# A change to a kernel

A Trainium2 kernel in Tile. Each change is traced through the code before it is run; then its result is given, and at the end why.

## The inputs

The reference program's inputs, by name, type and shape:

~~~text
L0_attn_x: float32 [1, 2048, 512]
L0_attn_ln1_g: float32 [512]
L0_attn_ln1_b: float32 [512]
L0_attn_ln2_g: float32 [512]
L0_attn_ln2_b: float32 [512]
L0_attn_tm_decay: float32 [512]
L0_attn_tm_first: float32 [512]
L0_attn_tm_mk: float32 [1, 1, 512]
L0_attn_tm_mv: float32 [1, 1, 512]
L0_attn_tm_mr: float32 [1, 1, 512]
L0_attn_Wk: float32 [512, 512]
L0_attn_Wv: float32 [512, 512]
L0_attn_Wr: float32 [512, 512]
L0_attn_Wo: float32 [512, 512]
L0_attn_cm_mk: float32 [1, 1, 512]
L0_attn_cm_mr: float32 [1, 1, 512]
L0_attn_Wkey: float32 [2048, 512]
L0_attn_Wval: float32 [512, 2048]
L0_attn_Wcr: float32 [512, 512]
L0_ffn_w_gate_up: float32 [4096, 512]
L0_ffn_w_down: float32 [512, 2048]
~~~

## The kernel

This version passes the check below.

~~~python
from collections import deque
from contextlib import ExitStack
import concourse.bass as bass
import concourse.tile as tile
from concourse import mybir
from concourse._compat import with_exitstack
from concourse.masks import make_identity
F32 = mybir.dt.float32
AF = mybir.ActivationFunctionType
ALU = mybir.AluOpType
I32 = mybir.dt.int32
SYNC = mybir.DependencyInfo(mybir.DependencyClass.Sync, mybir.DependencyReason.SCHED_ONLY)
P = 128
H = 512
NC = H // P
TB = 512
NT = TB // P
HB = TB // 2
EPS = 1e-5
PLAIN = 2
WAIT = 5
STEP = 1.72
SHARE = 0.88
WARM = 44
PP0 = -1e38
LN1G, LN1B, LN2G, LN2B, FIRST, MK, MV, MR, CK, CR = range(10)
NVEC = 10
WK, WV, WR, WO, WCR = range(5)
WKEY = 5
WVAL = 9
WG = 13
WU = 17
WDN = 21
NW = 25
A11, A12, A22, A21, S1, S2, S3, S4 = range(8)
B11, B12, B21, B22, T1, T2, T4 = range(7)
T3 = B12
@with_exitstack
def rwkv_ffn_kernel(
    ctx: ExitStack,
    tc: tile.TileContext,
    x: bass.AP,
    vecs: bass.AP,
    w: bass.AP,
    out: bass.AP,
):
    nc = tc.nc
    ntok = x.shape[0]
    NB = ntok // TB
    x_t = x.rearrange("(b t p) h -> b p t h", t=NT, p=P)
    out_t = out.rearrange("(b t p) h -> b p t h", t=NT, p=P)
    const = ctx.enter_context(tc.tile_pool(name="const", bufs=1))
    wring = ctx.enter_context(tc.tile_pool(name="wring", bufs=12))
    tokp = ctx.enter_context(tc.tile_pool(name="tokp", bufs=5))
    htp = ctx.enter_context(tc.tile_pool(name="htp", bufs=2))
    opp = ctx.enter_context(tc.tile_pool(name="opp", bufs=3))
    qp = ctx.enter_context(tc.tile_pool(name="qp", bufs=36))
    prep = ctx.enter_context(tc.tile_pool(name="prep", bufs=6))
    small = ctx.enter_context(tc.tile_pool(name="small", bufs=3))
    ps = ctx.enter_context(tc.tile_pool(name="ps", bufs=8, space=bass.MemoryType.PSUM))
    dram = ctx.enter_context(tc.tile_pool(name="dram", bufs=1, space=bass.MemoryType.DRAM))
    def q_tile(name):
        return qp.tile([P, 2, HB], F32, tag="q", name=name)
    def tok_tile(name):
        return tokp.tile([P, NT, H], F32, tag="tok", name=name)
    def bank():
        return ps.tile([P, 2, HB], F32, tag="ps", name="ps")
    sums = [
        dram.tile([4, P, 2, HB], F32, tag=f"sum{n}", name=f"sum{n}") for n in range(NW)
    ]
    latest = []
    def paced(load):
        if latest:
            tc.add_manual_dep(load.ins, latest[0], SYNC, reason="pace")
    def raw_quarters(n, eng):
        raw = []
        for k in range(4):
            t = wring.tile([P, 2, HB], F32, tag="w", name="w")
            eng.dma_start(t, w[n, k])
            raw.append(t)
        return raw
    def prepare(n, pool):
        raw = []
        for k in range(4):
            tag = "q" if pool is qp else "raw"
            t = pool.tile([P, 2, HB], F32, tag=tag, name=tag)
            paced(nc.gpsimd.dma_start(t, w[n, k]))
            raw.append(t)
        yield 1
        a11, a12, a22, a21 = raw
        for k, o, i0, i1, op in (
            (0, a22, a21, a22, ALU.add),
            (2, a21, a11, a21, ALU.subtract),
            (1, a11, a22, a11, ALU.subtract),
            (3, a12, a12, a11, ALU.subtract),
        ):
            tt(o, i0, i1, op)
            nc.gpsimd.dma_start(sums[n][k], o)
            yield
    def weight(n, q):
        if q >= 4:
            need_sums(n)
        t = wring.tile([P, 2, HB], F32, tag="w", name="w")
        nc.sync.dma_start(t, w[n, q] if q < 4 else sums[n][q - 4])
        return t
    def load_x(b, queues=None):
        t = tok_tile("x")
        for k in range(NT):
            eng = queues[k] if queues else nc.sync
            paced(eng.dma_start(t[:, k, :], x_t[b][:, k, :]))
        return t
    spent = [0.0]
    slack = [0.0]
    put_off = deque()
    background = deque()
    def cost(n, fixed=0.135, per=0.00107):
        spent[0] += max(0.17, fixed + per * n)
    def later(fn, ticks=1):
        put_off.append([ticks - 1, fn])
    def flush():
        while put_off:
            put_off.popleft()[1]()
    def run_one(wait):
        ready, gen, name = background[0]
        if ready is not None and not ready():
            assert not wait, name
            return False
        try:
            r = next(gen)
        except StopIteration:
            background.popleft()
            finished.add(name)
            return True
        return wait or r is None
    finished = set()
    preps = deque()
    credit = [0.0, 0.0]
    def prep_one():
        item = preps[0]
        if item[1] > 0:
            return False
        try:
            if next(item[2]) is not None:
                item[1] = WAIT
        except StopIteration:
            preps.popleft()
            finished.add(("sums", item[0]))
            if len(preps) > 1 and item[3] > 1:
                begin(preps[1])
            elif preps:
                begin(preps[0])
        return True
    def begin(item):
        if not item[4]:
            item[4] = True
            next(item[2])
            item[1] = WAIT
    def prepare_all(ns, pool, depth):
        empty = not preps
        for n in ns:
            preps.append([n, 0, prepare(n, pool), depth, False])
        if empty:
            for item in list(preps)[:depth]:
                begin(item)
    def need_sums(n):
        while ("sums", n) not in finished:
            begin(preps[0])
            preps[0][1] = 0
            prep_one()
    def due():
        for item in put_off:
            item[0] -= 1
        while put_off and put_off[0][0] < 0:
            put_off.popleft()[1]()
    def tick(length=STEP):
        for item in preps:
            item[1] -= 1
        slack[0] = max(min(slack[0] + SHARE * length - spent[0], 2.5), -2.5)
        spent[0] = 0.0
        credit[0] = min(credit[0] + credit[1], 2.0)
        while slack[0] > 0 and (background or preps):
            go = False
            if preps and credit[0] >= 1 and prep_one():
                credit[0] -= 1
                go = True
            elif background:
                go = run_one(False)
            slack[0] -= spent[0]
            spent[0] = 0.0
            if not go:
                break
    def push(name, gen, ready=None):
        background.append((ready, gen, name))
    def urgent(name, gen):
        background.appendleft((None, gen, name))
    def need(name):
        while name not in finished:
            run_one(True)
        slack[0] = min(slack[0], 0.0)
        spent[0] = 0.0
    vec = const.tile([P, NVEC, NC], F32, name="vec")
    nc.scalar.dma_start(vec, vecs)
    xin = {0: load_x(0, (nc.sync, nc.scalar, nc.sync, nc.scalar))}
    first = {WK: raw_quarters(WK, nc.sync)}
    first[WR] = raw_quarters(WR, nc.scalar)
    first[WV] = raw_quarters(WV, nc.sync)
    ident = const.tile([P, P], F32, name="ident")
    make_identity(nc, ident)
    warm = const.tile([P, 1], F32, name="warm")
    nc.vector.memset(warm, 0.0)
    nc.scalar.activation(warm, warm, AF.Exp)
    pt = ps.tile([P, 2, HB], F32, tag="ps", name="warm")
    for _ in range(WARM):
        nc.tensor.transpose(pt[:, 0, 0:P], ident, ident)
    onem = const.tile([P, 5, NC], F32, name="onem")
    nfirst = const.tile([P, NC], F32, name="nfirst")
    def constants():
        nc.vector.tensor_scalar(onem, vec[:, MK : CR + 1, :], -1.0, 1.0, ALU.mult, ALU.add)
        nc.vector.tensor_scalar(nfirst, vec[:, FIRST, :], -1.0, PP0, ALU.mult, ALU.add)
    carry = {}
    for s in "ab":
        carry[s] = const.tile([P, NC, 1], F32, name=f"carry_{s}")
        nc.vector.memset(carry[s], 0.0)
    def vcol(row, c):
        return vec[:, row, c : c + 1]
    def size(ap):
        n = 1
        for d in ap.shape[1:]:
            n *= d
        return n
    def tt(out, a, b, op):
        nc.vector.tensor_tensor(out, a, b, op)
        cost(size(out))
    def ts(out, *args):
        nc.vector.tensor_scalar(out, *args)
        cost(size(out), 0.1, 0.00085)
    def stt(out, *args):
        nc.vector.scalar_tensor_tensor(out, *args)
        cost(size(out))
    def moments(src, mv):
        for t in range(NT):
            st = small.tile([P, 6], F32, tag="st", name="st")
            nc.vector.bn_stats(st, src[:, t, :])
            nc.vector.bn_aggr(mv[:, t, :], st)
            cost(512)
            cost(0)
            yield
    def rsqrt(v, y, n):
        a = small.tile([P, n], F32, tag=f"a{n}", name="a")
        yi = y.bitcast(I32)
        ts(yi, v.bitcast(I32), 1, None, ALU.logical_shift_right)
        ts(yi, yi, -1.0, float(0x5F3759DF), ALU.mult, ALU.add)
        yield
        for _ in range(3):
            stt(a, y, -0.5, y, ALU.mult, ALU.mult)
            tt(a, a, v, ALU.mult)
            stt(y, a, 1.5, y, ALU.add, ALU.mult)
            yield
    def scaled(src, dst, mv, rstd):
        for t in range(NT):
            ts(
                dst[:, t, :],
                src[:, t, :],
                mv[:, t, 0:1],
                rstd[:, t : t + 1],
                ALU.subtract,
                ALU.mult,
            )
            yield
    def transposed(h, evacuate):
        for c in range(NC):
            pt = bank()
            flat = pt.rearrange("p a b -> p (a b)")
            for t in range(NT):
                nc.tensor.transpose(
                    flat[:, t * P : (t + 1) * P], h[:, t, c * P : (c + 1) * P], ident
                )
            evacuate(c, flat)
            spent[0] += 0.4
            yield
    def shifted_norm(s, h, hT, g, b, then=None):
        nc.vector.tensor_copy(hT[:, :, 0:1], carry[s])
        cost(0)
        def evacuate(c, pt):
            nc.scalar.activation(
                hT[:, c, 1:], pt, AF.Identity, bias=vcol(b, c), scale=vcol(g, c)
            )
            if then is not None:
                then(c)
        yield from transposed(h, evacuate)
        yield 1
        nc.vector.tensor_copy(carry[s], hT[:, :, TB : TB + 1])
        cost(0)
    def sums_of(B):
        for o, i0, i1 in (T1, B12, B11), (T2, B22, T1), (T4, B21, T2), (T3, B22, B12):
            tt(B[o], B[i0], B[i1], ALU.subtract)
            yield
    live_ops = [0]
    def op_free():
        return live_ops[0] < 3
    def op_tile(name):
        assert op_free(), name
        live_ops[0] += 1
        m = opp.tile([P, 7, 2, HB], F32, tag="op", name=name)
        return m, [m[:, k] for k in range(7)]
    def op_done():
        live_ops[0] -= 1
    def mix(key, hT, row, plain=False, at_once=False):
        m, B = op_tile("mix")
        ops[key] = B
        def dst(c):
            k = c // 2
            return m[:, 2 * k : 2 * k + 2, c % 2, :]
        def shifted(c):
            nc.scalar.activation(
                dst(c),
                hT[:, c, 0:TB].rearrange("p (j t) -> p j t", j=2),
                AF.Copy,
                scale=onem[:, row - MK, c : c + 1],
            )
        def mixed(c):
            stt(
                dst(c),
                hT[:, c, 1:].rearrange("p (j t) -> p j t", j=2),
                vcol(row, c),
                dst(c),
                ALU.mult,
                ALU.add,
            )
        if at_once:
            return lambda c: (shifted(c), mixed(c))
        return mix_steps(B, shifted, mixed, plain)
    def mix_steps(B, shifted, mixed, plain):
        shifted(0)
        shifted(1)
        yield 1
        for c in range(NC):
            mixed(c)
            if c + 2 < NC:
                shifted(c + 2)
            yield
        if not plain:
            yield from sums_of(B)
    held = []
    def release():
        while held:
            held.pop(0)()
            tick()
    def pop_held():
        if held:
            held.pop(0)()
            tick()
    def unit(weights, Bs, sink, by_token, done=None, free=None, final=False):
        acc, tmp = {}, {}
        last = len(weights) - 1
        def product(z, a, b, first, between=None):
            if first:
                acc[z] = bank()
            pz = acc[z]
            wt = [weight(n, a) for n in weights]
            for g, wg in enumerate(wt):
                act = Bs[g][b]
                for m in range(2):
                    for k in range(2):
                        lo = slice(m * P, (m + 1) * P)
                        lhsT = act[:, k, lo] if by_token else wg[:, k, lo]
                        rhs = wg[:, k, :] if by_token else act[:, k, :]
                        mm = nc.tensor.matmul(
                            pz[:, m, :],
                            lhsT=lhsT,
                            rhs=rhs,
                            start=first and g == 0 and m == 0 and k == 0,
                            stop=g == last and k == 1,
                            skip_group_check=True,
                        )
                latest[:] = [mm.ins.name]
                due()
                if g < last:
                    tick()
                    if between is not None and g > 0:
                        between()
        def snapshot(name):
            tmp[name] = q_tile(name)
            nc.scalar.copy(tmp[name], acc["z"])
        def add(z, name):
            tt(tmp[name], acc[z], tmp[name], ALU.add)
        def step1():
            product("z", A11, B11, True, pop_held)
            snapshot("s1")
        def step2():
            product("v", A12, B21, True)
            add("v", "s1")
            sink(0, 0, tmp["s1"])
        def step3():
            product("z", S2, T2, False)
            snapshot("u2")
        def step4():
            product("x", S4, B22, True)
        def step5():
            product("z", S1, T1, False)
            snapshot("u4")
            def rest():
                add("x", "u4b")
                sink(0, 1, tmp["u4b"])
            def both():
                tt(tmp["u2"], tmp["u2"], tmp["u4"], ALU.subtract)
                tmp["u4b"] = tmp["u4"]
                rest()
            later(both, 1)
        def step6():
            product("z", S3, T3, False)
            sink(1, 1, acc["z"])
        def step7():
            if final:
                sink(1, 0, tmp["u2"])
                product("z", A22, T4, False)
                sink(1, 0, acc["z"], True)
                return
            product("z", A22, T4, False)
            add("z", "u2")
            sink(1, 0, tmp["u2"])
            if free is not None:
                free()
            if done is not None:
                later(done, 2)
        order = (step1, step2, None, step3, step4, None, step5)
        if last > 0:
            order = (step1, step4, step3, step2, step5)
        for s in order:
            if s is None:
                pop_held()
            else:
                s()
                tick()
        held.extend((step6, step7))
    def plain_unit(n, B, sink, by_token, done=None, free=None, chunks_first=False):
        wq = first.pop(n, None) or raw_quarters(n, nc.sync)
        acc = {}
        quads = [(i, j) for i in range(2) for j in range(2)]
        if chunks_first:
            order = [(kc, [q]) for kc in range(NC) for q in quads]
        else:
            order = [(kc, [q]) for q in quads for kc in range(NC)]
        for kc, qs in order:
            kb, k = divmod(kc, 2)
            for i, j in qs:
                if kc == 0:
                    acc[i, j] = bank()
                act = B[(B11, B12, B21, B22)[2 * kb + j]]
                wg = wq[(A11, A12, A21, A22)[2 * i + kb]]
                for m in range(2):
                    lo = slice(m * P, (m + 1) * P)
                    mm = nc.tensor.matmul(
                        acc[i, j][:, m, :],
                        lhsT=act[:, k, lo] if by_token else wg[:, k, lo],
                        rhs=wg[:, k, :] if by_token else act[:, k, :],
                        start=kc == 0 and m == 0,
                        stop=kc == NC - 1,
                        skip_group_check=True,
                    )
                latest[:] = [mm.ins.name]
                if kc % 2 == 1:
                    due()
                if kc == NC - 1:
                    sink(i, j, acc[i, j])
                if kc % 2 == 1:
                    tick()
        if free is not None:
            free()
        if done is not None:
            later(done, 2)
    def product_of(b, n, name, sink, by_token, done=None, free=op_done):
        if (b, name) not in ops:
            flush()
        need((b, name))
        B = ops.pop((b, name))
        if b < PLAIN and n <= WO:
            plain_unit(n, B, sink, by_token, done, free, b == 0 and name == "k")
        else:
            unit([n], [B], sink, by_token, done, free)
    x1s, ops, hTs = {}, {}, {}
    def residual(b, xb, mv, rstd):
        shift = small.tile([P, NT], F32, tag="shift", name="shift")
        tt(shift, mv[:, :, 0], rstd, ALU.mult)
        ts(shift, shift, -1.0, None, ALU.mult)
        x1 = tok_tile("x1")
        x1s[b] = x1
        for t in range(NT):
            nc.scalar.activation(
                x1[:, t, :],
                xb[:, t, :],
                AF.Identity,
                bias=shift[:, t : t + 1],
                scale=rstd[:, t : t + 1],
            )
            spent[0] += 0.4
            yield
    def time_norm(b):
        xb = xin.pop(b)
        mv = small.tile([P, NT, 2], F32, tag="mv", name="mv")
        yield from moments(xb, mv)
        var = small.tile([P, 2 * NT], F32, tag="var2", name="var2")
        ts(var[:, :NT], mv[:, :, 1], EPS, None, ALU.add)
        ts(var[:, NT:], mv[:, :, 1], 1.0 + EPS, EPS * EPS, ALU.mult, ALU.add)
        two = small.tile([P, 2 * NT], F32, tag="two", name="two")
        yield from rsqrt(var, two, 2 * NT)
        rstd, both = two[:, :NT], two[:, NT:]
        h = tok_tile("h")
        yield from scaled(xb, h, mv, both)
        hT = htp.tile([P, NC, TB + 1], F32, tag="hT", name="hT_a")
        hTs[b, "a"] = hT
        tails[b] = residual(b, xb, mv, rstd)
        if b == 0:
            constants()
            then = mix((0, "k"), hT, MK, True, True)
            finished.add((0, "k"))
            yield from shifted_norm("a", h, hT, LN1G, LN1B, then)
        else:
            yield 1
            yield from shifted_norm("a", h, hT, LN1G, LN1B)
    tails = {}
    def push_residual(b):
        def run():
            yield from tails.pop(b)
        push(("x1", b), run())
    def time_mix(b, name):
        row = {"k": MK, "r": MR, "v": MV}[name]
        yield from mix((b, name), hTs[b, "a"], row, b < PLAIN)
    def push_mix(b, name, gen):
        push((b, name), gen, op_free)
    qs = {}
    def k_unit(b):
        q = qs[b] = {}
        def sink(i, j, c):
            r = q_tile("r")
            for o in range(2):
                n = 2 * i + o
                nc.scalar.activation(
                    r[:, o, :], c[:, o, :], AF.Relu, bias=nfirst[:, n : n + 1], scale=-1.0
                )
            e = q_tile("e")
            q[i, j] = e
            nc.scalar.activation(e, r, AF.Exp, scale=-1.0)
            nc.scalar.activation(r, r, AF.Exp)
            later(lambda: stt(e, e, 0.5, r, ALU.mult, ALU.mult), 2)
        product_of(b, WK, "k", sink, False)
    def r_unit(b):
        q = qs[b]
        def sink(i, j, c):
            sg = q_tile("sg")
            nc.scalar.activation(sg, c, AF.Tanh, scale=0.5)
            later(lambda: stt(q[i, j], sg, 1.0, q[i, j], ALU.add, ALU.mult), 1)
        product_of(b, WR, "r", sink, False)
    def hidden_sums(key, q, plain=False):
        B = {B11: q[0, 0], B12: q[0, 1], B21: q[1, 0], B22: q[1, 1]}
        ops[key] = B
        if plain:
            finished.add(key)
        else:
            for t in (T1, T2, T4):
                B[t] = q_tile("t")
            urgent(key, sums_of(B))
    def v_unit(b):
        q = qs[b]
        def sink(i, j, c):
            tt(q[i, j], c, q[i, j], ALU.mult)
        def done():
            hidden_sums((b, "g"), q, b < PLAIN)
        product_of(b, WV, "v", sink, False, done)
    def block_view(t, i, j):
        return t[:, 2 * j : 2 * j + 2, i * HB : (i + 1) * HB]
    def out_unit(b):
        need(("x1", b))
        def sink(i, j, c):
            v = block_view(x1s[b], i, j)
            tt(v, c, v, ALU.add)
        product_of(b, WO, "g", sink, True, free=None)
    gates = {}
    def channel_norm(b):
        x1 = x1s[b]
        mv = small.tile([P, NT, 2], F32, tag="mv", name="mv")
        yield from moments(x1, mv)
        var = small.tile([P, NT], F32, tag="var", name="var")
        ts(var, mv[:, :, 1], EPS, None, ALU.add)
        rstd = small.tile([P, NT], F32, tag="rstd", name="rstd")
        yield from rsqrt(var, rstd, NT)
        h = tok_tile("h")
        yield from scaled(x1, h, mv, rstd)
        hT = htp.tile([P, NC, TB + 1], F32, tag="hT", name="hT_b")
        hTs[b, "b"] = hT
        yield 1
        yield from shifted_norm("b", h, hT, LN2G, LN2B)
    def channel_mix(b, name):
        yield from mix((b, name), hTs[b, "b"], {"cr": CR, "ck": CK}[name])
    def gate_unit(b):
        def sink(i, j, c):
            s = q_tile("sr")
            nc.scalar.activation(s, c, AF.Tanh, scale=0.5)
            gates[b, i, j] = s
        product_of(b, WCR, "cr", sink, True)
    def up_unit(b, g):
        s = {}
        def sink(i, j, c):
            t = q_tile("s")
            nc.scalar.activation(t, c, AF.Silu)
            s[i, j] = t
        unit(
            [WKEY + g],
            [ops[b, "ck"]],
            sink,
            False,
            lambda: hidden_sums((b, g), s),
            op_done if g == 3 else None,
        )
    resid = [dram.tile([P, NT, H], F32, tag=f"res{b}", name=f"res{b}") for b in range(NB)]
    class Lazy:
        def __init__(self, key):
            self.key = key
        def __getitem__(self, b):
            while self.key not in ops:
                assert put_off, self.key
                flush()
            if b in (T1, T2, T3, T4):
                while self.key not in finished:
                    run_one(True)
            return ops[self.key][b]
    def down_unit(b):
        def sink(i, j, c):
            s = gates.pop((b, i, j))
            stt(s, s, 1.0, c, ALU.add, ALU.mult)
            v = block_view(x1s[b], i, j)
            stt(v, s, 0.5, v, ALU.mult, ALU.add)
        def done():
            nc.sync.dma_start(resid[b], x1s.pop(b))
        unit([WVAL + g for g in range(4)], [Lazy((b, g)) for g in range(4)], sink, True, done)
    rs = {}
    loads = {}
    def load_resid(b):
        r = tok_tile("resid")
        paced(nc.sync.dma_start(r, resid[b]))
        loads[b] = r, load_x(b)
    def ffn_in(b):
        r, xr = loads.pop(b)
        for t in range(NT):
            tt(r[:, t, :], r[:, t, :], xr[:, t, :], ALU.add)
            yield
        rs[b] = r
        mv = small.tile([P, NT, 2], F32, tag="mv", name="mv")
        yield from moments(r, mv)
        var = small.tile([P, NT], F32, tag="var", name="var")
        ts(var, mv[:, :, 1], EPS, None, ALU.add)
        rstd = small.tile([P, NT], F32, tag="rstd", name="rstd")
        yield from rsqrt(var, rstd, NT)
        z = tok_tile("z")
        yield from scaled(r, z, mv, rstd)
        m, B = op_tile("zT")
        ops[b, "z"] = B
        yield 1
        def evacuate(c, pt):
            k = c // 2
            nc.scalar.copy(
                m[:, 2 * k : 2 * k + 2, c % 2, :], pt.rearrange("p (j t) -> p j t", j=2)
            )
        yield from transposed(z, evacuate)
        yield 1
        yield from sums_of(B)
    gated = {}
    def ffn_gate(b, g):
        s = gated[b, g] = {}
        def sink(i, j, c):
            t = q_tile("s")
            nc.scalar.activation(t, c, AF.Silu)
            s[i, j] = t
        unit([WG + g], [ops[b, "z"]], sink, False)
    def ffn_up(b, g):
        s = gated.pop((b, g))
        def sink(i, j, c):
            tt(s[i, j], c, s[i, j], ALU.mult)
        unit(
            [WU + g],
            [ops[b, "z"]],
            sink,
            False,
            lambda: hidden_sums((b, "f", g), s),
            op_done if g == 3 else None,
        )
    def ffn_down(b):
        final = b == NB - 1
        def sink(i, j, c, last=False):
            v = block_view(rs[b], i, j)
            tt(v, c, v, ALU.add)
            if final and (i, j) == (1, 0) and not last:
                return
            eng = nc.sync if final else nc.gpsimd
            eng.dma_start(
                out_t[b][:, 2 * j : 2 * j + 2, i * HB : (i + 1) * HB],
                rs[b][:, 2 * j : 2 * j + 2, i * HB : (i + 1) * HB],
            )
        unit(
            [WDN + g for g in range(4)],
            [Lazy((b, "f", g)) for g in range(4)],
            sink,
            True,
            final=final,
        )
    early = [WCR] + [WKEY + g for g in range(4)] + [WVAL + g for g in range(4)]
    late = [n + g for g in range(4) for n in (WG, WU)] + [WDN + g for g in range(4)]
    ctx.enter_context(
        tc.manual_schedule(
            engines={mybir.EngineType.PE, mybir.EngineType.DVE, mybir.EngineType.Activation}
        )
    )
    push("norm0", time_norm(0))
    need("norm0")
    for n in "rv":
        push_mix(0, n, time_mix(0, n))
    push_residual(0)
    credit[1] = 0.5
    k_unit(0)
    prepare_all(early, qp, 2)
    xin[1] = load_x(1)
    push("norm1", time_norm(1))
    for n in "krv":
        push_mix(1, n, time_mix(1, n))
    push_residual(1)
    r_unit(0)
    v_unit(0)
    k_unit(1)
    out_unit(0)
    push("normb0", channel_norm(0))
    push_mix(0, "cr", channel_mix(0, "cr"))
    push_mix(0, "ck", channel_mix(0, "ck"))
    r_unit(1)
    v_unit(1)
    prepare_all((WK, WR, WV, WO), prep, 1)
    for b in range(NB):
        nxt = b + 2 < NB
        if nxt:
            xin[b + 2] = load_x(b + 2)
        if b == NB - 1:
            load_resid(0)
        gate_unit(b)
        if b + 1 < NB:
            out_unit(b + 1)
        need((b, "ck"))
        if nxt:
            push(f"norm{b + 2}", time_norm(b + 2))
        for g in range(4):
            up_unit(b, g)
            if b == 1 and g == 0:
                prepare_all(late, prep, 1)
                credit[1] = 0.33
            if g == 0:
                if nxt:
                    push_mix(b + 2, "k", time_mix(b + 2, "k"))
                    push_residual(b + 2)
                    push_mix(b + 2, "r", time_mix(b + 2, "r"))
                if b + 1 < NB:
                    push(f"normb{b + 1}", channel_norm(b + 1))
                if nxt:
                    push_mix(b + 2, "v", time_mix(b + 2, "v"))
                if b + 1 < NB:
                    push_mix(b + 1, "cr", channel_mix(b + 1, "cr"))
                    push_mix(b + 1, "ck", channel_mix(b + 1, "ck"))
        if b == NB - 1:
            push(("ffn", 0), ffn_in(0), op_free)
        down_unit(b)
        if nxt:
            for n, u in (("k", k_unit), ("r", r_unit), ("v", v_unit)):
                u(b + 2)
    for b in range(NB):
        for g in range(4):
            if b == 0 or g > 0:
                need(("ffn", b))
                ffn_gate(b, g)
            if g == 0 and b + 1 < NB:
                load_resid(b + 1)
            ffn_up(b, g)
            if g == 1 and b + 1 < NB:
                push(("ffn", b + 1), ffn_in(b + 1), op_free)
        if b + 1 < NB:
            need(("ffn", b + 1))
            ffn_gate(b + 1, 0)
        ffn_down(b)
    release()
    flush()
def _layout(inputs):
    import numpy as np
    def get(name):
        return np.asarray(inputs["L0_" + name])
    x = np.ascontiguousarray(get("attn_x").reshape(-1, H))
    names = ["ln1_g", "ln1_b", "ln2_g", "ln2_b", "tm_first", "tm_mk", "tm_mv", "tm_mr", "cm_mk", "cm_mr"]
    vecs = np.stack([get("attn_" + n).reshape(NC, P).T for n in names], axis=1)
    gu = get("ffn_w_gate_up")
    half = gu.shape[0] // 2
    gate, up = gu[:half], gu[half:]
    key, val, down = get("attn_Wkey"), get("attn_Wval"), get("ffn_w_down")
    blocks = [get("attn_" + n) for n in ("Wk", "Wv", "Wr", "Wo", "Wcr")]
    blocks += [key[j * H : (j + 1) * H] for j in range(4)]
    blocks += [val[:, j * H : (j + 1) * H] for j in range(4)]
    blocks += [gate[j * H : (j + 1) * H] for j in range(4)]
    blocks += [up[j * H : (j + 1) * H] for j in range(4)]
    blocks += [down[:, j * H : (j + 1) * H] for j in range(4)]
    def quarter(m, i, j):
        q = m[i * HB : (i + 1) * HB, j * HB : (j + 1) * HB]
        return q.T.reshape(2, P, HB).transpose(1, 0, 2)
    w = np.stack(
        [
            np.stack([quarter(m, i, j) for i, j in ((0, 0), (0, 1), (1, 1), (1, 0))])
            for m in blocks
        ]
    )
    return {"x": x, "vecs": np.ascontiguousarray(vecs), "w": np.ascontiguousarray(w)}
def kernel(**inputs):
    import concourse.bacc as bacc
    from concourse.bass_utils import run_bass_kernel_spmd
    shape = tuple(inputs["L0_attn_x"].shape)
    nc = bacc.Bacc("TRN2", target_bir_lowering=False, num_devices=1)
    arrays, args = {}, []
    for name, a in _layout(inputs).items():
        arrays[f"in_{name}"] = a
        args.append(
            nc.dram_tensor(f"in_{name}", a.shape, mybir.dt.from_np(a.dtype), kind="ExternalInput").ap()
        )
    o = nc.dram_tensor("out_0", arrays["in_x"].shape, F32, kind="ExternalOutput").ap()
    with tile.TileContext(nc) as tc:
        rwkv_ffn_kernel(tc, *args, o)
    r = run_bass_kernel_spmd(nc, [arrays], core_ids=[0])
    return r.results[0]["out_0"].reshape(shape)
~~~

## The check

Each version is built for the chip and then run in the instruction-level simulator with its race detector on. The run must end, and the outputs must be finite and agree with the reference within bounds. A version can fail by a data race, a semaphore race, a deadlock, NaN or inf, wrong values, a read of memory that it has not written, or a refusal by the build. The simulator fills memory that was never written with NaN and refuses most reads of bytes that still belong to an earlier tile. Tile gives a tile its slot at its first write; tiles of one tag take their slots in the order in which the code first writes them, while other ready work may be reordered; a deadlock over slots is found when the kernel is built. The race detector takes semaphore waits and drains, with what follows from them, as order. Queue order serves between TensorE's matmuls and transposes, except in the row-tile case below; on another engine it does not order a compute instruction's write after an earlier compute instruction's read, whatever the distance. It also counts as data races, when nothing orders them, two engines on one PSUM bank and 32-partition quadrant, reads included; two matmuls from different row tiles of one tiling mode into one bank and quadrant; and two Pool instructions in which different Q7 cores both read or both write the same 16 partitions, the cores being counted from each operand's start partition. A wait on an engine's compute instruction covers its earlier compute instructions. Most reads of SBUF or PSUM bytes last written under another tensor's name are refused, padding included.

## Change 1, to the kernel above

~~~diff
--- before.py
+++ after.py
@@ -120,18 +120,28 @@
     def flush():
         while put_off:
             put_off.popleft()[1]()
+    def step(item, wait):
+        try:
+            r = next(item[1])
+        except StopIteration:
+            background.remove(item)
+            finished.add(item[2])
+            return True
+        return True if wait or r is None else None
     def run_one(wait):
-        ready, gen, name = background[0]
-        if ready is not None and not ready():
-            assert not wait, name
-            return False
-        try:
-            r = next(gen)
-        except StopIteration:
-            background.popleft()
-            finished.add(name)
-            return True
-        return wait or r is None
+        blocked = False
+        assert background or not wait
+        for item in list(background)[:3]:
+            ready = item[0]
+            if ready is not None and not item[3]:
+                if blocked or not ready():
+                    assert not wait, item[2]
+                    blocked = True
+                    continue
+                item[3] = True
+            if step(item, wait):
+                return True
+        return False
     finished = set()
     preps = deque()
     credit = [0.0, 0.0]
@@ -190,9 +200,9 @@
             if not go:
                 break
     def push(name, gen, ready=None):
-        background.append((ready, gen, name))
+        background.append([ready, gen, name, False])
     def urgent(name, gen):
-        background.appendleft((None, gen, name))
+        background.appendleft([None, gen, name, False])
     def need(name):
         while name not in finished:
             run_one(True)
@@ -238,7 +248,7 @@
         nc.vector.scalar_tensor_tensor(out, *args)
         cost(size(out))
     def moments(src, mv):
-        for t in range(NT):
+        for t in range(src.shape[1]):
             st = small.tile([P, 6], F32, tag="st", name="st")
             nc.vector.bn_stats(st, src[:, t, :])
             nc.vector.bn_aggr(mv[:, t, :], st)
@@ -278,15 +288,13 @@
             evacuate(c, flat)
             spent[0] += 0.4
             yield
-    def shifted_norm(s, h, hT, g, b, then=None):
+    def shifted_norm(s, h, hT, g, b):
         nc.vector.tensor_copy(hT[:, :, 0:1], carry[s])
         cost(0)
         def evacuate(c, pt):
             nc.scalar.activation(
                 hT[:, c, 1:], pt, AF.Identity, bias=vcol(b, c), scale=vcol(g, c)
             )
-            if then is not None:
-                then(c)
         yield from transposed(h, evacuate)
         yield 1
         nc.vector.tensor_copy(carry[s], hT[:, :, TB : TB + 1])
@@ -302,11 +310,12 @@
         assert op_free(), name
         live_ops[0] += 1
         m = opp.tile([P, 7, 2, HB], F32, tag="op", name=name)
-        return m, [m[:, k] for k in range(7)]
+        return m, {k: m[:, k] for k in range(7)}
     def op_done():
         live_ops[0] -= 1
-    def mix(key, hT, row, plain=False, at_once=False):
+    def mix(key, hT, row, plain=False):
         m, B = op_tile("mix")
+        B["key"] = key
         ops[key] = B
         def dst(c):
             k = c // 2
@@ -327,10 +336,6 @@
                 ALU.mult,
                 ALU.add,
             )
-        if at_once:
-            return lambda c: (shifted(c), mixed(c))
-        return mix_steps(B, shifted, mixed, plain)
-    def mix_steps(B, shifted, mixed, plain):
         shifted(0)
         shifted(1)
         yield 1
@@ -339,6 +344,7 @@
             if c + 2 < NC:
                 shifted(c + 2)
             yield
+        finished.add(B["key"])
         if not plain:
             yield from sums_of(B)
     held = []
@@ -438,7 +444,7 @@
         acc = {}
         quads = [(i, j) for i in range(2) for j in range(2)]
         if chunks_first:
-            order = [(kc, [q]) for kc in range(NC) for q in quads]
+            order = [(kc, [(i, j)]) for j in range(2) for kc in range(NC) for i in range(2)]
         else:
             order = [(kc, [q]) for q in quads for kc in range(NC)]
         for kc, qs in order:
@@ -469,39 +475,49 @@
             free()
         if done is not None:
             later(done, 2)
+    class Lazy:
+        def __init__(self, key, plain=False):
+            self.key = key
+            self.sums = () if plain else (T1, T2, T3, T4)
+        def __getitem__(self, b):
+            while self.key not in ops:
+                assert put_off, self.key
+                flush()
+            if b in self.sums:
+                while (*self.key, "t") not in finished:
+                    run_one(True)
+            return ops[self.key][b]
     def product_of(b, n, name, sink, by_token, done=None, free=op_done):
         if (b, name) not in ops:
             flush()
-        need((b, name))
-        B = ops.pop((b, name))
-        if b < PLAIN and n <= WO:
+        plain = b < PLAIN and n <= WO
+        B = Lazy((b, name), plain)
+        if name != "g":
+            need((b, name))
+        if plain:
             plain_unit(n, B, sink, by_token, done, free, b == 0 and name == "k")
         else:
             unit([n], [B], sink, by_token, done, free)
     x1s, ops, hTs = {}, {}, {}
-    def residual(b, xb, mv, rstd):
-        shift = small.tile([P, NT], F32, tag="shift", name="shift")
-        tt(shift, mv[:, :, 0], rstd, ALU.mult)
-        ts(shift, shift, -1.0, None, ALU.mult)
+    def residual(b, xb, cols):
         x1 = tok_tile("x1")
         x1s[b] = x1
-        for t in range(NT):
-            nc.scalar.activation(
-                x1[:, t, :],
-                xb[:, t, :],
-                AF.Identity,
-                bias=shift[:, t : t + 1],
-                scale=rstd[:, t : t + 1],
-            )
+        for t, (mean, scale) in enumerate(cols):
+            shift = small.tile([P, 1], F32, tag="shift", name="shift")
+            stt(shift, mean, -1.0, scale, ALU.mult, ALU.mult)
+            nc.scalar.activation(x1[:, t, :], xb[:, t, :], AF.Identity, bias=shift, scale=scale)
             spent[0] += 0.4
             yield
+    def affine(var, mv):
+        n = mv.shape[1]
+        ts(var[:, :n], mv[:, :, 1], EPS, None, ALU.add)
+        ts(var[:, n : 2 * n], mv[:, :, 1], 1.0 + EPS, EPS * EPS, ALU.mult, ALU.add)
     def time_norm(b):
         xb = xin.pop(b)
         mv = small.tile([P, NT, 2], F32, tag="mv", name="mv")
         yield from moments(xb, mv)
         var = small.tile([P, 2 * NT], F32, tag="var2", name="var2")
-        ts(var[:, :NT], mv[:, :, 1], EPS, None, ALU.add)
-        ts(var[:, NT:], mv[:, :, 1], 1.0 + EPS, EPS * EPS, ALU.mult, ALU.add)
+        affine(var, mv)
         two = small.tile([P, 2 * NT], F32, tag="two", name="two")
         yield from rsqrt(var, two, 2 * NT)
         rstd, both = two[:, :NT], two[:, NT:]
@@ -509,15 +525,63 @@
         yield from scaled(xb, h, mv, both)
         hT = htp.tile([P, NC, TB + 1], F32, tag="hT", name="hT_a")
         hTs[b, "a"] = hT
-        tails[b] = residual(b, xb, mv, rstd)
-        if b == 0:
-            constants()
-            then = mix((0, "k"), hT, MK, True, True)
-            finished.add((0, "k"))
-            yield from shifted_norm("a", h, hT, LN1G, LN1B, then)
-        else:
-            yield 1
-            yield from shifted_norm("a", h, hT, LN1G, LN1B)
+        tails[b] = residual(b, xb, [(mv[:, t, 0:1], rstd[:, t : t + 1]) for t in range(NT)])
+        yield 1
+        yield from shifted_norm("a", h, hT, LN1G, LN1B)
+    def first_norm():
+        xb = xin.pop(0)
+        hT = htp.tile([P, NC, TB + 1], F32, tag="hT", name="hT_a")
+        hTs[0, "a"] = hT
+        h = tok_tile("h")
+        m, B = op_tile("mix")
+        ops[0, "k"] = B
+        finished.add((0, "k"))
+        nc.vector.tensor_copy(hT[:, :, 0:1], carry["a"])
+        cols = []
+        for j in range(2):
+            mv = small.tile([P, 2, 2], F32, tag="mv", name="mv")
+            for _ in moments(xb[:, 2 * j : 2 * j + 2, :], mv):
+                pass
+            var = small.tile([P, 4], F32, tag="var2", name="var2")
+            affine(var, mv)
+            two = small.tile([P, 4], F32, tag="two", name="two")
+            for _ in rsqrt(var, two, 4):
+                pass
+            for t in range(2):
+                cols.append((mv[:, t, 0:1], two[:, t : t + 1]))
+                ts(
+                    h[:, 2 * j + t, :],
+                    xb[:, 2 * j + t, :],
+                    mv[:, t, 0:1],
+                    two[:, 2 + t : 3 + t],
+                    ALU.subtract,
+                    ALU.mult,
+                )
+            if j == 0:
+                constants()
+            at = slice(j * HB, (j + 1) * HB)
+            after = slice(j * HB + 1, (j + 1) * HB + 1)
+            for c in range(NC):
+                pt = bank()
+                for t in range(2):
+                    nc.tensor.transpose(
+                        pt[:, 0, t * P : (t + 1) * P],
+                        h[:, 2 * j + t, c * P : (c + 1) * P],
+                        ident,
+                    )
+                nc.scalar.activation(
+                    hT[:, c, after],
+                    pt[:, 0, :],
+                    AF.Identity,
+                    bias=vcol(LN1B, c),
+                    scale=vcol(LN1G, c),
+                )
+                d = m[:, 2 * (c // 2) + j, c % 2, :]
+                nc.scalar.activation(d, hT[:, c, at], AF.Copy, scale=onem[:, 0, c : c + 1])
+                stt(d, hT[:, c, after], vcol(MK, c), d, ALU.mult, ALU.add)
+            yield
+        tails[0] = residual(0, xb, cols)
+        nc.vector.tensor_copy(carry["a"], hT[:, :, TB : TB + 1])
     tails = {}
     def push_residual(b):
         def run():
@@ -527,7 +591,7 @@
         row = {"k": MK, "r": MR, "v": MV}[name]
         yield from mix((b, name), hTs[b, "a"], row, b < PLAIN)
     def push_mix(b, name, gen):
-        push((b, name), gen, op_free)
+        push((b, name, "t"), gen, op_free)
     qs = {}
     def k_unit(b):
         q = qs[b] = {}
@@ -554,12 +618,10 @@
     def hidden_sums(key, q, plain=False):
         B = {B11: q[0, 0], B12: q[0, 1], B21: q[1, 0], B22: q[1, 1]}
         ops[key] = B
-        if plain:
-            finished.add(key)
-        else:
+        if not plain:
             for t in (T1, T2, T4):
                 B[t] = q_tile("t")
-            urgent(key, sums_of(B))
+            urgent((*key, "t"), sums_of(B))
     def v_unit(b):
         q = qs[b]
         def sink(i, j, c):
@@ -606,24 +668,13 @@
             s[i, j] = t
         unit(
             [WKEY + g],
-            [ops[b, "ck"]],
+            [Lazy((b, "ck"))],
             sink,
             False,
             lambda: hidden_sums((b, g), s),
             op_done if g == 3 else None,
         )
     resid = [dram.tile([P, NT, H], F32, tag=f"res{b}", name=f"res{b}") for b in range(NB)]
-    class Lazy:
-        def __init__(self, key):
-            self.key = key
-        def __getitem__(self, b):
-            while self.key not in ops:
-                assert put_off, self.key
-                flush()
-            if b in (T1, T2, T3, T4):
-                while self.key not in finished:
-                    run_one(True)
-            return ops[self.key][b]
     def down_unit(b):
         def sink(i, j, c):
             s = gates.pop((b, i, j))
@@ -662,6 +713,7 @@
                 m[:, 2 * k : 2 * k + 2, c % 2, :], pt.rearrange("p (j t) -> p j t", j=2)
             )
         yield from transposed(z, evacuate)
+        finished.add((b, "z"))
         yield 1
         yield from sums_of(B)
     gated = {}
@@ -671,14 +723,14 @@
             t = q_tile("s")
             nc.scalar.activation(t, c, AF.Silu)
             s[i, j] = t
-        unit([WG + g], [ops[b, "z"]], sink, False)
+        unit([WG + g], [Lazy((b, "z"))], sink, False)
     def ffn_up(b, g):
         s = gated.pop((b, g))
         def sink(i, j, c):
             tt(s[i, j], c, s[i, j], ALU.mult)
         unit(
             [WU + g],
-            [ops[b, "z"]],
+            [Lazy((b, "z"))],
             sink,
             False,
             lambda: hidden_sums((b, "f", g), s),
@@ -710,8 +762,9 @@
             engines={mybir.EngineType.PE, mybir.EngineType.DVE, mybir.EngineType.Activation}
         )
     )
-    push("norm0", time_norm(0))
-    need("norm0")
+    for _ in first_norm():
+        pass
+    slack[0] = spent[0] = 0.0
     for n in "rv":
         push_mix(0, n, time_mix(0, n))
     push_residual(0)
@@ -763,7 +816,7 @@
                     push_mix(b + 1, "cr", channel_mix(b + 1, "cr"))
                     push_mix(b + 1, "ck", channel_mix(b + 1, "ck"))
         if b == NB - 1:
-            push(("ffn", 0), ffn_in(0), op_free)
+            push((0, "z", "t"), ffn_in(0), op_free)
         down_unit(b)
         if nxt:
             for n, u in (("k", k_unit), ("r", r_unit), ("v", v_unit)):
@@ -771,15 +824,15 @@
     for b in range(NB):
         for g in range(4):
             if b == 0 or g > 0:
-                need(("ffn", b))
+                need((b, "z"))
                 ffn_gate(b, g)
             if g == 0 and b + 1 < NB:
                 load_resid(b + 1)
             ffn_up(b, g)
             if g == 1 and b + 1 < NB:
-                push(("ffn", b + 1), ffn_in(b + 1), op_free)
+                push((b + 1, "z", "t"), ffn_in(b + 1), op_free)
         if b + 1 < NB:
-            need(("ffn", b + 1))
+            need((b + 1, "z"))
             ffn_gate(b + 1, 0)
         ffn_down(b)
     release()
~~~

### Trace

1. The hunks, in order.
   - `run_one` now walks `list(background)[:3]` through `step`. Items become lists with a started flag `item[3]`.
   - `moments` loops over `src.shape[1]`.
   - `shifted_norm` and `mix` lose `then`/`at_once`. `B` becomes a dict with `"key"`, and `mix` adds its key to `finished` before the sums.
   - The `chunks_first` order goes by column half `j`.
   - `Lazy` moves up and waits for `(*key, "t")`. `product_of` passes a `Lazy`.
   - `residual` takes `cols` and makes a `[P, 1]` shift per token tile.
   - `time_norm` has one path. `first_norm` does block 0 in two halves (tags hT, tok, op, mv, var2, two, ps).
   - `push_mix`, `hidden_sums`, the ffn pushes and the needs get new names.

2. `first_norm`, j=0. `moments` covers xb rows 0 and 1, `affine` fills `var[:, :2]` and `var[:, 2:4]`, and `two` is [P,4]. `h` rows 0 and 1 are written from `two[:, 2+t]`. Two transposes fill `pt[:, 0, 0:256]` and the activation reads exactly `pt[:, 0, :]`, so the unwritten half of the bank is never read. `hT[:, c, 1:257]` is written, and then `hT[:, c, 0:256]` is read, whose column 0 came from `tensor_copy(hT[:, :, 0:1], carry["a"])`. For j=1, columns 257..512 are written and 256..511 read, column 256 being from j=0. The destination `m[:, 2*(c//2)+j, c%2, :]` matches B11, B12, B21, B22 = 0, 1, 2, 3. `constants()` runs at j=0 before the first use of `onem`. This part is correct.

3. Can the small ring (3 slots) starve? Block 0 holds two `mv` and two `two` tiles until residual(0), and norm1 takes a third. `push_residual(0)` stands ahead of norm1 in the queue. Residual's `yield`s are None, so norm1 is not passed over it, and the ring suffices. `shift` is consumed right away by its activation.

4. Plain order in `k_unit(0)`: j=0 with kc 0..3 and i 0..1, then j=1. `acc[i, j]` is opened at kc=0 with start only at m=0. That clears the bank's bits once, so m=1 overwrites at clear bits, as the PSUM page of the Trainium skill describes. Each bank is a separate tile, so no other group's bits are lost. The ticks stay 8: odd kc, 2 i, 2 j.

5. `Lazy` in `product_of`: for `"g"` with b<2, `self.sums` is empty and `ops[(b,"g")]` is set in `done`. The missing key is met by `flush()`. For b>=2 the name `(b,"g","t")` is finished by the urgent item. `down_unit` uses `(b, g)` and `ffn_down` uses `(b,"f",g)`, whose sums end as `(b,g,"t")` and `(b,"f",g,"t")`. The names agree.

6. Now `run_one(False)`. `step` returns True for a None yield, but for `yield 1` it evaluates `True if wait or r is None else None`, which is None. The loop then goes on to the next item in the same call. Formerly a `yield 1` ended the call and the head item stayed the only one run. Question: which items follow a generator that yields 1 before it has produced what they read?

7. Queue for block 1: norm1, (1,"k","t"), (1,"r","t"), (1,"v","t"), x1. `time_norm(1)` does:
   ~~~
   hTs[b, "a"] = hT
   tails[b] = ...
   yield 1
   yield from shifted_norm("a", h, hT, LN1G, LN1B)
   ~~~
   At that `yield 1`, hT is only declared. Its first write is `nc.vector.tensor_copy(hT[:, :, 0:1], carry[s])`, inside `shifted_norm`, after the yield. The next item is (1,"k","t"), whose ready is only `op_free`.

8. Is `op_free()` true then? live_ops: 1 after `first_norm`, then 2 with r0 and 3 with v0. `free()` at the end of `k_unit(0)` brings it to 2. norm1 is pushed only after `k_unit(0)`, so its run up to that yield happens with live_ops at most 2. So `not ready()` is False, `item[3] = True`, and `step` enters `time_mix(1,"k")`. `hTs[1,"a"]` exists, so no KeyError stops it. `mix` takes the op tile and runs `shifted(0)` and `shifted(1)`, ScalarE activations reading `hT[:, 0, 0:TB]` and `hT[:, 1, 0:TB]`.

9. Is that yield met in a tick rather than under `need`, where `wait` makes step return True? `r_unit(0)` and `v_unit(0)` give 16 ticks of 0.88*1.72 = 1.51, about 24 in all. Sinks take about 8*0.68 = 5.4 and preparations about 16*0.5*0.68 = 5.4. About 13 remain. Up to the yield, norm1 costs 4*(0.68+0.17) = 3.4 for moments, 11 small operations plus the two affines at 0.17 = 2.2, and 4*0.535 = 2.1 for scaling, some 7.7. Any rest of residual(0) is at most 2.3. The yield is reached inside a tick. No `need` intervenes there: (0,"r") and (0,"v") enter `finished` at the end of their four mixed chunks, earlier in the queue.

10. Do later chances exist if that count is slightly off? `channel_norm(0)` has the same `yield 1` between `hTs[b, "b"] = hT` and `shifted_norm`, followed by (0,"cr","t"). There live_ops is at most r1 and v1 once k1 is freed. The same holds for norm2 to the last block when op tiles are free. One of them is met in a tick in any case.

11. What the machine does. The activations are emitted on ScalarE ahead of the DVE carry copy and ahead of the ScalarE evacuations that fill hT. Dependencies follow program order, so the reads cannot be moved after those writes; the writes wait on the reads instead. The bytes read belong to hT of block 1, which nobody has written under that name: the second hT slot is fresh. The read is of unwritten memory. If it were run with NaN there, NaN would follow into the mix, but the read itself comes first.

12. The second `yield 1`, inside `shifted_norm` after `transposed`, is harmless: every column is written by then. The `yield 1` of `mix` lets a neighbouring item start, and its inputs are already written. In `ffn_in`, the first `yield 1` could let a following item run, but its followers there are not consumers of `m`.

13. Weighing: `first_norm`, the PSUM groups, the names and the rings hold. The early start of the mix at norm1's first `yield 1` is fixed by the emission order, hence certain on every schedule, and first met at block 1. The forecast is a read of a never-written hT tile. The remaining doubt is whether the build reports it first, because a tile gets its slot only at its first write.

Verdict before the run: it reads memory that it has not written, or goes out of bounds (chance of passing: 7 in 100).

### Result

The version read memory that it had not written, or went out of bounds.

~~~text
RuntimeError: Attempt to read data for sbuf tensor hT_a_539 (id: 82) accessed memory that's uninitialized
~~~

## Trying a fix

Steps 6 to 8 found it: `hT_a_539` is an `hT_a` tile that `mix` reads before its first write. A repair must hold the mixes until `shifted_norm` is done. `channel_norm` has the same gap, so both publish `hTs` late and `push_mix` tests it; block 0 already publishes.

~~~diff
--- before.py
+++ after.py
@@ -525,8 +525,8 @@
         yield from scaled(xb, h, mv, both)
         hT = htp.tile([P, NC, TB + 1], F32, tag="hT", name="hT_a")
-        hTs[b, "a"] = hT
         tails[b] = residual(b, xb, [(mv[:, t, 0:1], rstd[:, t : t + 1]) for t in range(NT)])
         yield 1
         yield from shifted_norm("a", h, hT, LN1G, LN1B)
+        hTs[b, "a"] = hT
     def first_norm():
         xb = xin.pop(0)
@@ -592,5 +592,6 @@
         yield from mix((b, name), hTs[b, "a"], row, b < PLAIN)
     def push_mix(b, name, gen):
-        push((b, name, "t"), gen, op_free)
+        s = "b" if name in ("cr", "ck") else "a"
+        push((b, name, "t"), gen, lambda: op_free() and (b, s) in hTs)
     qs = {}
     def k_unit(b):
@@ -650,7 +651,7 @@
         yield from scaled(x1, h, mv, rstd)
         hT = htp.tile([P, NC, TB + 1], F32, tag="hT", name="hT_b")
-        hTs[b, "b"] = hT
         yield 1
         yield from shifted_norm("b", h, hT, LN2G, LN2B)
+        hTs[b, "b"] = hT
     def channel_mix(b, name):
         yield from mix((b, name), hTs[b, "b"], {"cr": CR, "ck": CK}[name])
~~~

No mix pushed by `push_mix` can start before its whole hT is written in program order. Each norm stands ahead of its mixes, so under `wait` a mix at the head finds its key in `hTs` and the assertion stays quiet. A residual may still pass a norm at `yield 1`, with five tok tiles live at most by this count. The doubt left is a ring deadlock or a later fault that this read hid. Chance of passing: 80 in 100.

The patched version passed the check.

The run confirms the gate on `hTs` in the simulator; the patched version was not run on a chip. It cures the fault. "until `shifted_norm` is done" asks slightly too much: every column is written by its inner `yield 1`, so an overlap with the carry copy is given up. The count of five tok tiles stays unproven, and so does the need for the `channel_norm` half, which no run tested alone.

## Why change 1 failed

In the passing kernel `run_one` stepped only `background[0]`, and a `yield 1` returned False and ended the tick's loop. A mix pushed by `push_mix` could therefore not start until its norm had left the queue; the queue's order protected the read, and `op_free` alone was enough as a gate.

The rule comes from the message and the stated check: most reads of never-written bytes are refused, that of these activations included. A chip would be harmed (not run), since the code emits the mix before the norm that fills its input, and it would use leftover bytes.

The trace in hindsight. The forecast was right, by the right cause. Steps 6 to 8 decided it.

Step 12 is false in "its inputs are already written": when mix k starts early, its own `yield 1` lets (1,"r","t"), third in the window, start on the same unwritten hT if an op tile is free.

Step 9's "No `need` intervenes there" holds only in the sense that no `need` steps norm1: `product_of` does call `need` in `r_unit(0)` and `v_unit(0)`, and each call caps the slack at 0, so its total of ticks is only rough.

Step 10's "in any case" was a guess. The result settles that a norm of kind hT_a meets the yield in a tick; that its block is 1 is likely, but the message does not give it.

To carry over. When a cooperative scheduler that ran only its head item is changed to run later items too, check at each yield that lets it pass on which tiles are already published but not yet written, and whether each follower's ready test covers its producer.
